# A change to a kernel

A Trainium2 kernel in raw Bass for eight cores. Each change is traced through the code before it is run; then its result is given, and at the end why.

## The inputs

From the reference program:

~~~python
kernel_name = 'mk_seq_postln_d1_jaxref_2048_bf9530'
def setup_inputs(seed: int = 0):
    np.random.seed(seed)
    _w = jnp.asarray
    def _L0_attn_setup():
        import jax, jax.numpy as jnp
        import numpy as np
        D_MODEL = 2048
        N_HEADS = 32
        N_KV_HEADS = 8
        HEAD_DIM = D_MODEL // N_HEADS
        ROPE_THETA = 10000.0
        def _build_rope_cache(seq_len, head_dim, theta):
            half = head_dim // 2
            inv_freq = 1.0 / theta ** (jnp.arange(half, dtype=jnp.float32) / half)
            pos = jnp.arange(seq_len, dtype=jnp.float32)
            freqs = jnp.outer(pos, inv_freq)
            return (jnp.cos(freqs), jnp.sin(freqs))
        def _apply_rope(x, cos, sin):
            x_even = x[..., ::2]
            x_odd = x[..., 1::2]
            c = cos[None, None]
            s = sin[None, None]
            rot_even = x_even * c - x_odd * s
            rot_odd = x_even * s + x_odd * c
            return jnp.stack((rot_even, rot_odd), axis=-1).reshape(x.shape)
        key = jax.random.key(seed)
        k0, k1, k2, k3, k4 = jax.random.split(key, 5)
        B, S = (2, 2048)
        scale = 0.02
        x = jax.random.normal(k0, (B, S, D_MODEL), dtype=jnp.float32)
        Wq = jax.random.normal(k1, (D_MODEL, N_HEADS * HEAD_DIM), dtype=jnp.float32) * scale
        Wk = jax.random.normal(k2, (D_MODEL, N_KV_HEADS * HEAD_DIM), dtype=jnp.float32) * scale
        Wv = jax.random.normal(k3, (D_MODEL, N_KV_HEADS * HEAD_DIM), dtype=jnp.float32) * scale
        Wo = jax.random.normal(k4, (D_MODEL, D_MODEL), dtype=jnp.float32) * scale
        return {'x': x, 'Wq': Wq, 'Wk': Wk, 'Wv': Wv, 'Wo': Wo}
    _L0_attn_in = _L0_attn_setup()
    def _L0_ffn_setup():
        import jax, jax.numpy as jnp
        import numpy as np
        DIM = 2048
        HID = 5632
        ZERO_POINT = 128.0
        def _qlinear(x, wq, scale):
            W = (wq.astype(jnp.float32) - ZERO_POINT) * scale[:, None]
            return jnp.einsum('bsd,hd->bsh', x, W)
        key = jax.random.key(seed)
        ks = jax.random.split(key, 7)
        B, S = (4, 2048)
        sg = jax.random.uniform(ks[1], (HID,)) * (0.02 / np.sqrt(DIM)) + 0.0001
        su = jax.random.uniform(ks[3], (HID,)) * (0.02 / np.sqrt(DIM)) + 0.0001
        sd = jax.random.uniform(ks[5], (DIM,)) * (0.02 / np.sqrt(HID)) + 0.0001
        return {'x': jax.random.normal(ks[0], (B, S, DIM), dtype=jnp.float32), 'wq_gate': jax.random.randint(ks[2], (HID, DIM), 0, 256, dtype=jnp.int32), 's_gate': sg, 'wq_up': jax.random.randint(ks[4], (HID, DIM), 0, 256, dtype=jnp.int32), 's_up': su, 'wq_down': jax.random.randint(ks[6], (DIM, HID), 0, 256, dtype=jnp.int32), 's_down': sd}
    _L0_ffn_in = _L0_ffn_setup()
    _d = {
        "L0_attn_x": _L0_attn_in["x"],
        "L0_attn_Wq": _L0_attn_in["Wq"],
        "L0_attn_Wk": _L0_attn_in["Wk"],
        "L0_attn_Wv": _L0_attn_in["Wv"],
        "L0_attn_Wo": _L0_attn_in["Wo"],
        "L0_ffn_wq_gate": _L0_ffn_in["wq_gate"],
        "L0_ffn_s_gate": _L0_ffn_in["s_gate"],
        "L0_ffn_wq_up": _L0_ffn_in["wq_up"],
        "L0_ffn_s_up": _L0_ffn_in["s_up"],
        "L0_ffn_wq_down": _L0_ffn_in["wq_down"],
        "L0_ffn_s_down": _L0_ffn_in["s_down"],
    }
    _x0 = _d["L0_attn_x"]
    _d["L0_attn_x"] = jax.random.normal(jax.random.fold_in(jax.random.key(seed), 1), (4, 2048, 2048), dtype=_x0.dtype)
    del _x0
    return _d
~~~

## The kernel

This version passes the check below. Parts that the changes do not touch are left out, as marked.

~~~python
import os
import numpy as np
import ml_dtypes
from contextlib import ExitStack
import concourse.bass as bass
import concourse.mybir as mybir
from concourse.bass_utils import run_bass_kernel_spmd
F32 = mybir.dt.float32
BF16 = mybir.dt.bfloat16
I32 = mybir.dt.int32
AF = mybir.ActivationFunctionType
ALU = mybir.AluOpType
B, S, D = 4, 2048, 2048
NHQ, NKV, HD = 32, 8, 64
HID = 5632
THETA = 10000.0
EPS = 1e-5
ND = D // 128
NH = HID // 128
NO = 1024
NT = 8
GRP = 11
NG = NH // GRP
EXPB = -24.0
KB = 1024
_EVEN = [h for h in range(NHQ) if (h // 4) % 2 == 0]
_ODD = [h for h in range(NHQ) if (h // 4) % 2 == 1]
SLOT_HEADS = []
# ... lines 29 to 31 left out
NP = NHQ // 2
UNITS = []
# ... lines 34 to 40 left out
            _o += 512 - 128 * _lo
        UNITS.append((_b, _segs, _us1[0][0] // 2 >= 4 * _b))
NU = len(UNITS)
FIRSTU = [0, 5]
LASTU = [4, 17]
MASKED = [u for u in range(NU) if UNITS[u][2]]
NM = len(MASKED)
R = 8
PV_AT = {6: [0, 1], 7: [2, 3], 8: [4], 12: [5, 6], 13: [7, 8], 14: [9, 10, 11], 16: [12, 13, 14]}
PV_NEXT = [15, 16, 17]
Q_AT = {0: (0, 4), 2: (4, 8), 3: (8, 12), 4: (12, 16), 5: (16, 20), 8: (20, 22), 9: (22, 26), 10: (26, 29),
        11: (29, 32)}
WO_AT = {8: (0, 0, 4), 9: (0, 4, 8), 10: (0, 8, 12), 11: (0, 12, 15), 15: (1, 0, 4), 17: (1, 4, 8)}
WO_FROM = {0: 15, 1: 8}
SEQ = [(0, 0), (1, 0), (0, 1), (1, 1)] + [(c, th) for c in range(2, NH) for th in range(2)]
DONE = [max(q for q, s in enumerate(SEQ) if s[0] == c) + 1 for c in range(NH)]
WBANK = [6, 7, 0, 1, 2, 3, 4, 5]
def _own_positions(half):
    return np.concatenate([np.arange((2 * s + half) * 128, (2 * s + half + 1) * 128) for s in range(NT)])
def build_program():
    nc = bass.Bass("TRN2", target_bir_lowering=False)
    x_d = nc.dram_tensor("x", [4, 128, ND * 512], F32, kind="ExternalInput").ap()
    xt_d = nc.dram_tensor("xt", [NT, 128, D], F32, kind="ExternalInput").ap()
    wq_d = nc.dram_tensor("wq", [16, 128, 2048], F32, kind="ExternalInput").ap()
    wk_d = nc.dram_tensor("wk", [8, 128, 1024], F32, kind="ExternalInput").ap()
    wv_d = nc.dram_tensor("wv", [8, 128, 1024], F32, kind="ExternalInput").ap()
    wo_d = nc.dram_tensor("wo", [4, 128, ND * 512], F32, kind="ExternalInput").ap()
    wg_d = nc.dram_tensor("wg", [NH, 128, 2048], I32, kind="ExternalInput").ap()
    wu_d = nc.dram_tensor("wu", [NH, 128, 2048], I32, kind="ExternalInput").ap()
    wd_d = nc.dram_tensor("wd", [NH, 128, 2048], I32, kind="ExternalInput").ap()
    sg_d = nc.dram_tensor("sg", [128, NH], F32, kind="ExternalInput").ap()
    su_d = nc.dram_tensor("su", [128, NH], F32, kind="ExternalInput").ap()
    sd_d = nc.dram_tensor("sd", [128, D], F32, kind="ExternalInput").ap()
    id_d = nc.dram_tensor("ident", [128, 128], F32, kind="ExternalInput").ap()
    ck_d = nc.dram_tensor("ck", [128, S], F32, kind="ExternalInput").ap()
    sk_d = nc.dram_tensor("sk", [128, S], F32, kind="ExternalInput").ap()
    msk_d = nc.dram_tensor("msk", [128, 256], F32, kind="ExternalInput").ap()
    out_d = nc.dram_tensor("out", [NT, 128, D], F32, kind="ExternalOutput").ap()
    st = ExitStack()
    with st:
        arena = st.enter_context(nc.sbuf_tensor("arena", [128, 206 * KB], mybir.dt.uint8))
        base0 = 16512
        def at(name, off, cols, dt):
            return nc.alloc_sbuf_tensor_at(name, [128, cols], dt, offset=base0 + off)
        def sem(name):
            return st.enter_context(nc.semaphore(name))
# ... lines 87 to 97 left out
        A_ = 6 * KB
        Xf = at("Xf", A_, ND * S, BF16)
        X32 = at("X32", A_, NT * D, F32)
        T_ = A_ + 64 * KB
        Ck = at("Ck", T_, S, F32)
        Sk = at("Sk", T_ + 8 * KB, S, F32)
        K_ = T_ + 16 * KB
        kT = at("kT", K_, 4 * S, BF16)
        SdB = at("SdB", K_ + 8 * KB, D, F32)
        O_ = K_ + 16 * KB
        Wk = at("Wk", O_, ND * 512, BF16)
        Wv = at("Wv", O_ + 16 * KB, ND * 512, BF16)
        AoT = at("AoT", O_, 16 * NO, BF16)
        V_ = O_ + 32 * KB
        Vst = at("Vst", V_, 16 * 768, BF16)
        Xn = [at(f"Xn{i}", V_ + 16 * KB + i * 4 * KB, D, BF16) for i in range(2)]
        At = [at(f"At{i}", V_ + i * 2 * KB, NO, BF16) for i in range(GRP)]
        E_ = V_ + 24 * KB
        ExpT = at("ExpT", E_, R * 1024, BF16)
        Tmp = [at(f"Tmp{i}", E_ + 12 * KB + i * 2 * KB, 512, F32) for i in range(2)]
        L_ = E_ + 16 * KB
        Wq = [at(f"Wq{i}", L_ + (i + 1) * 4 * KB, 2048, BF16) for i in range(3)]
        qT = [at(f"qT{i}", L_ + 16 * KB + i * 2 * KB, NO, BF16) for i in range(2)]
        Sh = [at(f"Sh{i}", L_ + 20 * KB + i * 2 * KB, 512, F32) for i in range(2)]
        T1 = [at(f"T1{i}", L_ + 24 * KB + i * 2 * KB, 512, F32) for i in range(2)]
        Tr = at("Tr", L_ + 28 * KB, 512, F32)
        RB = at("RB", L_ + 30 * KB, 512, F32)
        Xb = at("Xb", L_, ND * NO, BF16)
        Wo = [at(f"Wo{i}", o, ND * 512, BF16) for i, o in enumerate((L_, K_, V_, E_))]
        Wg = [at(f"Wg{i}", o, 2048, BF16) for i, o in enumerate((T_, T_ + 8 * KB, K_))]
        Wu = [at(f"Wu{i}", o + 4 * KB, 2048, BF16) for i, o in enumerate((T_, T_ + 8 * KB, K_))]
        Wd = [at(f"Wd{i}", (O_ + i * 4 * KB) if i < 8 else E_ + (i - 8) * 4 * KB, 2048, BF16)
              for i in range(GRP)]
        with ExitStack() as ps:
            Bk = [ps.enter_context(nc.psum_tensor(f"Bk{i}", [128, 512], F32)) for i in range(8)]
        with ExitStack() as ps:
            Ps = [ps.enter_context(nc.psum_tensor(f"Ps{i}", [128, 1024], F32)) for i in range(2)]
            Po = [ps.enter_context(nc.psum_tensor(f"Po{i}", [128, 512], F32)) for i in range(2)]
            Pq = [ps.enter_context(nc.psum_tensor(f"Pq{i}", [128, 512], F32)) for i in range(2)]
        with ExitStack() as ps:
            Pt = [ps.enter_context(nc.psum_tensor(f"Pt{i}", [128, 1024], BF16)) for i in range(8)]
# ... lines 139 to 144 left out
        s_wq = [sem(f"wq{i}") for i in range(3)]
        s_xt = [sem(f"xt{i}") for i in range(4)]
        s_wo = [sem(f"wo{i}") for i in range(4)]
        s_wg = [sem(f"wg{i}") for i in range(3)]
        s_wu = [sem(f"wu{i}") for i in range(3)]
        s_wd = [sem(f"wd{i}") for i in range(GRP)]
        s_one, s_k, s_v, s_q, s_vcp, s_rope, s_rd = (
            sem(n) for n in ("one", "k", "v", "q", "vcp", "rope", "rd"))
        s_s, s_e, s_m, s_pv, s_qh, s_nt, s_na, s_norm = (
            sem(n) for n in ("s", "e", "m", "pv", "qh", "nt", "na", "norm"))
        s_y, s_res, s_bn, s_ag, s_sq, s_rs, s_nb, s_xn, s_tp, s_xbv, s_xba, s_xf = (
            sem(n) for n in ("y", "res", "bn", "ag", "sq", "rs", "nb", "xn", "tp", "xbv", "xba", "xf"))
        s_dg, s_du, s_dd, s_g, s_u, s_silu, s_a, s_dn, s_tm, s_ev, s_o, s_oh, s_out = (
            sem(n) for n in ("dg", "du", "dd", "g", "u", "silu", "a", "dn", "tm", "ev", "o", "oh", "outs"))
        Xf3 = Xf[:].rearrange("p (d t) -> p d t", t=S)
        def pe_k(t, nb, j, dcs):
            for dc in dcs:
                mm = t.matmul(Bk[j][:], Wk[:, dc * 512 + j * 128: dc * 512 + (j + 1) * 128],
                              Xf[:, dc * S + nb * 512: dc * S + (nb + 1) * 512],
                              start=(dc == 0), stop=(dc == 15))
            return mm
        def pe_v(t, nb, tt, bank, dcs):
            for dc in dcs:
                mm = t.matmul(Bk[bank][:],
                              Xf[:, dc * S + nb * 512 + tt * 128: dc * S + nb * 512 + (tt + 1) * 128],
                              Wv[:, dc * 512:(dc + 1) * 512], start=(dc == 0), stop=(dc == 15))
            return mm
        def pe_q(t, p, b, out, dcs):
            for dc in dcs:
                rhs = Xf[:, dc * S + b * 1024: dc * S + (b + 1) * 1024].rearrange(
                    "p (s c) -> p s c", c=256)[:, :, 0:128]
                mm = t.matmul(out.rearrange("p (s c) -> p s c", c=128),
                              Wq[p % 3][:, dc * 128:(dc + 1) * 128], rhs,
                              start=(dc == 0), stop=(dc == 15))
            return mm
        def pe_kv(t):
            for pc in range(8):
# ... lines 182 to 189 left out
                for tt in range(4):
                    mm = pe_v(t, 0, tt, 4 + tt, dcs)
                    if pc == 7:
                        mm.then_inc(s_v, 1)
            for nb in (1, 2):
                for pc in range(4):
                    t.wait_ge(s_x[4 * (nb - 1) + pc], 16)
                    for tt in range(4):
                        if pc == 0:
                            t.wait_ge(s_vcp, 4 * (nb - 1) + tt + 1)
                        mm = pe_v(t, nb, tt, 4 + tt, range(4 * pc, 4 * pc + 4))
                        if pc == 3:
                            mm.then_inc(s_v, 1)
                for j in range(4):
                    t.wait_ge(s_rope, 3 * (4 * (nb - 1) + j) + 2)
                    pe_k(t, nb, j, range(16)).then_inc(s_k, 1)
            for pc in range(4):
                t.wait_ge(s_x[8 + pc], 16)
            for j in range(4):
                t.wait_ge(s_rope, 3 * (8 + j) + 2)
                pe_k(t, 3, j, range(16)).then_inc(s_k, 1)
            t.wait_ge(s_wq[0], 16)
            for b in range(2):
                t.wait_ge(s_vcp, 8 + b + 1)
                pe_q(t, 0, b, Bk[4 + b][:], range(16)).then_inc(s_q, 1)
            for tt in range(4):
                if tt < 2:
                    t.wait_ge(s_vcp, 8 + 2 + tt + 1)
                else:
                    t.wait_ge(s_rope, 3 * (16 + tt - 2) + 2)
                pe_v(t, 3, tt, (6, 7, 4, 5)[tt], range(16)).then_inc(s_v, 1)
        def act_kv(a):
            a.wait_ge(s_one, 1)
            for kc in range(16):
                bank = 4 + kc % 4 if kc < 12 else (6, 7, 4, 5)[kc - 12]
                a.wait_ge(s_v, kc + 1)
                src = Bk[bank][:].rearrange("p (g e c) -> p g e c", e=2, c=64)
                dst = Vst[:, kc * 768:(kc + 1) * 768].rearrange("p (g e c) -> p g e c", e=3, c=64)
                a.copy(dst[:, :, 0:3:2, :], src).then_inc(s_vcp, 1)
        def dve_rope_in(v, r, src, cos, w):
            if r >= 2:
                v.wait_ge(s_rd, r - 1)
            v.stream_shuffle(Sh[r % 2][:], src, [i ^ 1 for i in range(32)]).then_inc(s_rope, 1)
            v.tensor_tensor(T1[r % 2][:].rearrange("p (s c) -> p s c", c=w),
                            src.rearrange("p (s c) -> p s c", c=w), cos, ALU.mult).then_inc(s_rope, 1)
        def dve_rope_out(v, r, dst, sin, w):
            sh = Sh[r % 2][:].rearrange("p (s c) -> p s c", c=w)
            v.wait_ge(s_rope, 3 * r + 1)
            v.tensor_tensor(sh, sh, sin, ALU.mult).then_inc(s_rope, 1)
            v.wait_ge(s_rope, 3 * r + 3)
            v.tensor_tensor(dst, T1[r % 2][:], Sh[r % 2][:], ALU.add).then_inc(s_rd, 1)
        def dve_q_in(v, p, b, src):
            v.wait_ge(s_q, 2 * p + b + 1)
            cos = Ck[:, b * 1024:(b + 1) * 1024].rearrange("p (s c) -> p s c", c=256)[:, :, 0:128]
            dve_rope_in(v, 16 + 2 * p + b, src, cos, 128)
        def dve_q_out(v, p, b):
            sin = Sk[:, b * 1024:(b + 1) * 1024].rearrange("p (s c) -> p s c", c=256)[:, :, 0:128]
            if p >= 2:
                v.wait_ge(s_s, NU * (p - 1))
            dve_rope_out(v, 16 + 2 * p + b, qT[p % 2][:, b * 512:(b + 1) * 512], sin, 128)
        def dve_kv(v):
            v.memset(Vst[:].rearrange("p (k e c) -> p k e c", e=3, c=64)[:, :, 1:2, :],
                     1.0).then_inc(s_one, 1)
            for r in range(16):
                nb, j = r // 4, r % 4
                if j == 0:
                    v.wait_ge(s_tab[nb], 32)
                v.wait_ge(s_k, r + 1)
                cos = Ck[:, nb * 512:(nb + 1) * 512].rearrange("p (s c) -> p s c", c=512)
                sin = Sk[:, nb * 512:(nb + 1) * 512].rearrange("p (s c) -> p s c", c=512)
                dve_rope_in(v, r, Bk[j][:], cos, 512)
                dve_rope_out(v, r, kT[:, j * S + nb * 512: j * S + (nb + 1) * 512], sin, 512)
            for b in range(2):
                dve_q_in(v, 0, b, Bk[4 + b][:])
                dve_q_out(v, 0, b)
        def pe_scores(t, p, u):
            b, segs, masked = UNITS[u]
            n, gp = NU * p + u, p // 4
            if n >= 2:
                t.wait_ge(s_e, n - 1)
            if u in FIRSTU:
                t.wait_ge(s_rd, 16 + 2 * p + b + 1)
            for kc, lo, o, w in segs:
                for e in range(2):
                    mm = t.matmul(Ps[n % 2][:, e * 512 + o: e * 512 + o + w],
                                  kT[64 * e:64 * e + 64, gp * S + kc * 128: gp * S + (kc + 1) * 128],
                                  qT[p % 2][64 * e:64 * e + 64, b * 512 + lo * 128:(b + 1) * 512],
                                  start=True, stop=True)
            mm.then_inc(s_s, 1)
        def pe_pv(t, p, units):
            gp = p // 4
            for e in range(2):
                for u in units:
                    b, segs, masked = UNITS[u]
                    n = NU * p + u
                    if e == 0:
                        t.wait_ge(s_e, n + 1)
                    if e == 0 and masked:
                        t.wait_ge(s_m, NM * p + MASKED.index(u) + 1)
                    if u in FIRSTU and p + b >= 1:
                        t.wait_ge((s_na, s_norm)[e], 2 * p + b)
                    for kc, lo, o, w in segs:
                        c = (n % R) * 1024 + e * 512 + o
                        v0 = kc * 768 + gp * 192 + 64 * e
                        mm = t.matmul(Po[e][:, lo * 128:512], Vst[:, v0:v0 + 128], ExpT[:, c:c + w],
                                      start=(u in FIRSTU), stop=(u in LASTU and kc == segs[-1][0]))
                    if e == 1:
                        mm.then_inc(s_pv, 1)
        def pe_q_half(t, p, n):
            turn, dc = n // 16, n % 16
            for r in range(2):
                b = r ^ turn
                rows = slice(64 * r, 64 * r + 64)
                rhs = Xf[rows, dc * S + b * 1024: dc * S + (b + 1) * 1024].rearrange(
                    "p (s c) -> p s c", c=256)[:, :, 0:128]
                mm = t.matmul(Pq[b][:].rearrange("p (s c) -> p s c", c=128),
                              Wq[p % 3][rows, dc * 128:(dc + 1) * 128], rhs,
                              start=(n == 0), stop=(n == 31))
            return mm
        def pe_attn(t):
            t.wait_ge(s_vcp, 16)
            for p in range(NP):
                for u in range(NU):
                    pe_scores(t, p, u)
                    if u == 1 and p >= 1:
                        pe_pv(t, p - 1, PV_NEXT)
                    if u in PV_AT:
                        pe_pv(t, p, PV_AT[u])
                    if u in Q_AT and p < NP - 1:
                        lo, hi = Q_AT[u]
                        if lo == 0:
                            t.wait_ge(s_wq[(p + 1) % 3], 16 * ((p + 1) // 3 + 1))
                            if p >= 1:
                                t.wait_ge(s_rope, 3 * (16 + 2 * p + 1) + 2)
                        if lo == 16:
                            t.wait_ge(s_qh, p + 1)
                        for n in range(lo, hi):
                            mm = pe_q_half(t, p + 1, n)
                        if hi == 16:
                            mm.then_inc(s_qh, 1)
                        if hi == 32:
                            mm.then_inc(s_q, 2)
                    if u in WO_AT and p == NP - 1:
                        if u == 8:
                            t.wait_ge(s_wo[0], 16)
                            t.wait_ge(s_rope, 3 * 48)
                        tt, lo, hi = WO_AT[u]
                        pe_wo_tile(t, 0, tt, range(lo, hi))
            pe_pv(t, NP - 1, PV_NEXT)
        def act_attn(a):
            for p in range(NP):
                for u in range(NU):
                    n = NU * p + u
                    a.wait_ge(s_s, n + 1)
                    if n >= R:
                        a.wait_ge(s_pv, n - R + 1)
                    a.activation(ExpT[:, (n % R) * 1024:(n % R + 1) * 1024], Ps[n % 2][:],
                                 AF.Exp, bias=np.float32(EXPB), scale=np.float32(0.125)).then_inc(s_e, 1)
        def dve_mask(v, p, u):
            b, segs, masked = UNITS[u]
            n = NU * p + u
            v.wait_ge(s_e, n + 1)
            parts = ExpT[:, (n % R) * 1024:(n % R + 1) * 1024].rearrange("p (e i c) -> p e i c", e=2, c=128)
            odd = [kc % 2 for kc, lo, o, w in segs]
            if len(segs) == 1:
                parts = parts[:, :, 0:1, :]
                m = Msk[:, odd[0] * 128:odd[0] * 128 + 128].unsqueeze(1).unsqueeze(1).to_broadcast([128, 2, 1, 128])
            elif odd[0] == odd[1]:
                parts = parts[:, :, 0:4:3, :]
                m = Msk[:, odd[0] * 128:odd[0] * 128 + 128].unsqueeze(1).unsqueeze(1).to_broadcast([128, 2, 2, 128])
            else:
                parts = parts[:, :, 0:3:2, :]
                m = Msk[:].rearrange("p (i c) -> p i c", c=128).unsqueeze(1).to_broadcast([128, 2, 2, 128])
            v.tensor_tensor(parts, parts, m, ALU.mult).then_inc(s_m, 1)
        def dve_norm(v, p, b):
            it = 2 * p + b
            v.wait_ge(s_pv, NU * p + LASTU[b] + 1)
            if it >= 1:
                v.wait_ge(s_norm, it)
            v.transpose(Tr[0:64, :], Po[0][64:128, :]).then_inc(s_nt, 1)
            v.transpose(Tr[64:128, :], Po[1][0:64, :]).then_inc(s_nt, 1)
            v.wait_ge(s_nt, 4 * it + 2)
            v.reciprocal(R16[:], Tr[:].rearrange("p (j c) -> p j c", c=32)[:, :, 0:1]).then_inc(s_nt, 1)
            v.wait_ge(s_nt, 4 * it + 3)
            v.transpose(RB[:].rearrange("p (j c) -> p j c", c=32),
                        R16[:].unsqueeze(2).to_broadcast([128, 16, 32])).then_inc(s_nt, 1)
            o = p * NO + b * 512
            v.wait_ge(s_nt, 4 * it + 4)
            v.tensor_tensor(AoT[0:64, o:o + 512], Po[0][0:64, :], RB[0:64, :], ALU.mult).then_inc(s_na, 1)
            v.tensor_tensor(AoT[64:128, o:o + 512], Po[1][64:128, :], RB[64:128, :],
                            ALU.mult).then_inc(s_norm, 1)
        def dve_attn(v):
            v.wait_ge(s_const, 32)
            for p in range(NP):
                dve_mask(v, p, 0)
                if p >= 1:
                    dve_norm(v, p - 1, 1)
                for u in range(1, 5):
                    dve_mask(v, p, u)
                dve_norm(v, p, 0)
                if p < NP - 1:
                    dve_q_in(v, p + 1, 0, Pq[0][:])
                    dve_q_out(v, p + 1, 0)
                dve_mask(v, p, 13)
                dve_mask(v, p, 14)
                if p < NP - 1:
                    dve_q_in(v, p + 1, 1, Pq[1][:])
                for u in range(15, 18):
                    dve_mask(v, p, u)
                if p < NP - 1:
                    dve_q_out(v, p + 1, 1)
            dve_norm(v, NP - 1, 1)
        def pe_tr(t, tt):
            t.wait_ge(s_xn, tt + 1)
            for hf in range(2):
                bank = WBANK[(tt - hf) % 8]
                if hf == 1 and tt == 0:
                    t.wait_ge(s_res, 24)
                if hf == 1 and tt >= 1:
                    t.wait_ge(s_xbv, tt)
                for i in range(8):
                    dc = 8 * hf + i
                    mm = t.transpose(Pt[bank][:, i * 128:(i + 1) * 128],
                                     Xn[tt % 2][:, dc * 128:(dc + 1) * 128], Ident[:])
                mm.then_inc(s_tp, 1)
        def pe_wo_tile(t, fq, tt, dcs):
            for dc in dcs:
                mm = t.matmul(Bk[WBANK[tt]][:], AoT[:, dc * NO + tt * 128: dc * NO + (tt + 1) * 128],
                              Wo[fq][:, dc * 512:(dc + 1) * 512], start=(dc == 0), stop=(dc == 15))
            return mm
        def pe_wo(t):
            t.wait_ge(s_const, 32)
            for k in range(32):
                fq, tt = k // 8, k % 8
                if tt == 0:
                    t.wait_ge(s_wo[fq], 16)
                if k == 0:
                    t.wait_ge(s_norm, 31)
                if k == 2:
                    t.wait_ge(s_e, NU * NP)
                if k == 4:
                    t.wait_ge(s_norm, 32)
                if fq >= 1:
                    t.wait_ge(s_res, k - 7)
                if k == 31:
                    t.wait_ge(s_xba, 1)
                pe_wo_tile(t, fq, tt, range(WO_FROM.get(k, 0), 16)).then_inc(s_y, 1)
                if fq == 3 and tt >= 2:
                    pe_tr(t, tt - 2)
        def act_wo(a):
            for tt in range(NT):
                if tt >= 2:
                    act_xb(a, tt - 2)
                a.wait_ge(s_ag, tt + 1)
                a.activation(Sd1[:, tt:tt + 1], Mv[:, 2 * tt + 1:2 * tt + 2], AF.Sqrt,
                             bias=np.float32(EPS), scale=np.float32(1.0)).then_inc(s_sq, 1)
                a.wait_ge(s_nb, tt + 1)
                if tt >= 2:
                    a.wait_ge(s_tp, 2 * (tt - 1))
                if tt == 0:
                    a.wait_ge(s_y, 24)
                a.activation(Xn[tt % 2][:], X32[:, tt * D:(tt + 1) * D], AF.Identity,
                             bias=Nb[:, tt:tt + 1], scale=Rstd[:, tt:tt + 1]).then_inc(s_xn, 1)
            act_xb(a, 6)
            act_xb(a, 7)
        def act_xb(a, tt):
            a.wait_ge(s_tp, 2 * tt + 2)
            a.copy(Xb[:].rearrange("p (d t) -> p d t", t=NO)[:, 8:16, tt * 128:(tt + 1) * 128],
                   Pt[WBANK[(tt - 1) % 8]][:].rearrange("p (d t) -> p d t", t=128)).then_inc(s_xba, 1)
        def dve_xb(v, tt):
            v.wait_ge(s_tp, 2 * tt + 1)
            v.tensor_copy(Xb[:].rearrange("p (d t) -> p d t", t=NO)[:, 0:8, tt * 128:(tt + 1) * 128],
                          Pt[WBANK[tt]][:].rearrange("p (d t) -> p d t", t=128)).then_inc(s_xbv, 1)
        def dve_stats(v, n, tt, fq):
            k = 32 * n + 4 * tt + fq
            v.bn_stats(Stat[:, (4 * tt + fq) * 6:(4 * tt + fq + 1) * 6],
                       X32[:, tt * D + fq * 512: tt * D + (fq + 1) * 512]).then_inc(s_bn, 1)
        def dve_mean(v, n, tt, count):
            v.wait_ge(s_bn, count)
            v.bn_aggr(Mv[:, 2 * tt:2 * tt + 2],
                      Stat[:, 24 * tt:24 * tt + 24]).then_inc(s_ag, 1)
        def dve_rstd(v, n, tt):
            v.wait_ge(s_sq, 8 * n + tt + 1)
            v.reciprocal(Rstd[:, tt:tt + 1], Sd1[:, tt:tt + 1]).then_inc(s_rs, 1)
            v.wait_ge(s_rs, 8 * n + tt + 1)
            v.scalar_tensor_tensor(Nb[:, tt:tt + 1], Mv[:, 2 * tt:2 * tt + 1], -1.0,
                                   Rstd[:, tt:tt + 1], ALU.mult, ALU.mult).then_inc(s_nb, 1)
        def dve_deq(v, w, s_w, n, s_done):
            v.wait_ge(s_w, 16 * n)
            v.tensor_scalar(w[:], w[:], -128.0, 0.0, ALU.add, ALU.add).then_inc(s_done, 1)
        def dve_deq_gu(v, c):
            dve_deq(v, Wg[c % 3], s_wg[c % 3], c // 3 + 1, s_dg)
            dve_deq(v, Wu[c % 3], s_wu[c % 3], c // 3 + 1, s_du)
# ... lines 483 to 616 left out
        def _(t):
            pe_kv(t)
            pe_attn(t)
            pe_wo(t)
            pe_ffn(t)
        @block.scalar
        def _(a):
            act_kv(a)
            act_attn(a)
            act_wo(a)
            act_ffn(a)
        @block.vector
        def _(v):
            dve_kv(v)
            dve_attn(v)
            dve_wo(v)
            dve_ffn(v)
        @block.gpsimd
        def _(g):
# ... lines 636 to 641 left out
            for nb in range(1, 4):
                for pc in range(4):
                    g.dma_start(Xf3[:, 4 * pc:4 * pc + 4, nb * 512:(nb + 1) * 512],
                                x_d[nb, :, pc * 2048:(pc + 1) * 2048].rearrange("p (d t) -> p d t", t=512)
                                ).then_inc(s_x[4 * (nb - 1) + pc], 16)
            g.dma_start(Msk[:], msk_d).then_inc(s_const, 16)
            g.dma_start(Ident[:], id_d).then_inc(s_const, 16)
            for p in range(NP):
                if p >= 3:
                    g.wait_ge(s_q, 2 * (p - 2))
                g.dma_start(Wq[p % 3][:], wq_d[p]).then_inc(s_wq[p % 3], 16)
            g.wait_ge(s_q, 32)
            g.dma_start(Wo[0][:], wo_d[0]).then_inc(s_wo[0], 16)
            g.wait_ge(s_s, NU * NP)
            g.dma_start(Wo[1][:], wo_d[1]).then_inc(s_wo[1], 16)
            g.wait_ge(s_pv, NU * NP)
            g.dma_start(Wo[2][:], wo_d[2]).then_inc(s_wo[2], 16)
            g.dma_start(Wo[3][:], wo_d[3]).then_inc(s_wo[3], 16)
            for c in range(3):
                if c == 0:
                    g.wait_ge(s_rd, 48)
                elif c == 2:
                    g.wait_ge(s_y, 16)
                g.dma_start(Wg[c][:], wg_d[c]).then_inc(s_wg[c], 16)
                g.dma_start(Wu[c][:], wu_d[c]).then_inc(s_wu[c], 16)
            g.wait_ge(s_y, 32)
            for c in range(NH):
                if c >= 1:
# ... lines 670 to 707 left out
def _place(out, core, o):
    out[core // 2, _own_positions(core % 2), :] = np.asarray(o, np.float32).reshape(NO, D)
def _rope_tables(positions):
    half = 32
    inv = (1.0 / THETA ** (np.arange(half, dtype=np.float32) / half)).astype(np.float32)
    pos = np.asarray(positions, dtype=np.float32)
# ... lines 714 to 716 left out
    C = np.repeat(c, 2, axis=0)
    Sm = np.stack([-s, s], 1).reshape(64, -1)
    return np.ascontiguousarray(np.tile(C, (2, 1))), np.ascontiguousarray(np.tile(Sm, (2, 1)))
_PROG_CACHE = {}
def kernel(L0_attn_x, L0_attn_Wq, L0_attn_Wk, L0_attn_Wv, L0_attn_Wo,
# ... lines 722 to 724 left out
    Wq = np.asarray(L0_attn_Wq, np.float32)
    Wk = np.asarray(L0_attn_Wk, np.float32)
    Wv = np.asarray(L0_attn_Wv, np.float32)
    Wo = np.asarray(L0_attn_Wo, np.float32)
# ... lines 729 to 735 left out
    consts = {
# ... lines 737 to 747 left out
        "sd": np.ascontiguousarray(np.tile(s_d[None, :], (128, 1))),
# ... lines 749 to 752 left out
    for core in range(8):
# ... lines 754 to 771 left out
    for core in range(8):
# ... lines 773 to 775 left out
~~~

## The check

Each version is built for the chip and then run in the instruction-level simulator with its race detector on. The run must end, and the outputs must be finite and agree with the reference within bounds. A version can fail by a data race, a semaphore race, a deadlock, NaN or inf, wrong values, a read of memory that it has not written, or a refusal by the build. The simulator fills memory that was never written with NaN and refuses most reads of bytes that still belong to an earlier tile. The race detector takes semaphore waits and drains, with what follows from them, as order. Queue order serves between TensorE's matmuls and transposes, except in the row-tile case below; on another engine it does not order a compute instruction's write after an earlier compute instruction's read, whatever the distance. It also counts as data races, when nothing orders them, two engines on one PSUM bank and 32-partition quadrant, reads included; two matmuls from different row tiles of one tiling mode into one bank and quadrant; and two Pool instructions in which different Q7 cores both read or both write the same 16 partitions, the cores being counted from each operand's start partition. A wait on an engine's compute instruction covers its earlier compute instructions. Most reads of SBUF or PSUM bytes last written under another tensor's name are refused, padding included.

## Change 1, to the kernel above

~~~diff
--- before.py
+++ after.py
@@ -41,17 +41,32 @@
             _o += 512 - 128 * _lo
         UNITS.append((_b, _segs, _us1[0][0] // 2 >= 4 * _b))
 NU = len(UNITS)
-FIRSTU = [0, 5]
-LASTU = [4, 17]
+BLOCK = [range(0, 5), range(5, 18)]
 MASKED = [u for u in range(NU) if UNITS[u][2]]
 NM = len(MASKED)
 R = 8
-PV_AT = {6: [0, 1], 7: [2, 3], 8: [4], 12: [5, 6], 13: [7, 8], 14: [9, 10, 11], 16: [12, 13, 14]}
-PV_NEXT = [15, 16, 17]
-Q_AT = {0: (0, 4), 2: (4, 8), 3: (8, 12), 4: (12, 16), 5: (16, 20), 8: (20, 22), 9: (22, 26), 10: (26, 29),
-        11: (29, 32)}
-WO_AT = {8: (0, 0, 4), 9: (0, 4, 8), 10: (0, 8, 12), 11: (0, 12, 15), 15: (1, 0, 4), 17: (1, 4, 8)}
-WO_FROM = {0: 15, 1: 8}
+PV_AT = {0: (1, (13, 14)), 1: (1, (15, 16, 17)), 2: (0, (15, 16, 17)), 6: (0, (0, 1)), 7: (1, (0, 1, 2)),
+         8: (0, (2, 3, 4)), 9: (1, (3, 4)), 11: (1, (5,)), 13: (0, (5, 6, 7, 8)), 14: (1, (6, 7, 8)),
+         15: (1, (9, 10, 11, 12)), 16: (0, (9, 10, 11, 12, 13, 14))}
+Q_AT = {0: (0, 3), 1: (3, 4), 2: (4, 5), 3: (5, 8), 4: (8, 12), 5: (12, 16), 6: (16, 19), 8: (19, 20),
+        9: (20, 22), 10: (22, 25), 11: (25, 29), 12: (29, 32)}
+Q_FIRST = (8, 11)
+WO_AT = {4: (0, 4), 5: (4, 8), 6: (8, 11), 8: (11, 12), 9: (12, 14), 10: (14, 17), 11: (17, 21), 12: (21, 24),
+         13: (24, 25), 14: (25, 26), 17: (26, 30)}
+def _pv_order():
+    order = []
+    for p in range(NP + 1):
+        for u in sorted(PV_AT):
+            turn, units = PV_AT[u]
+            pp = p - 1 if units[0] > u else p
+            if 0 <= pp < NP:
+                order += [(pp, w, turn) for w in units]
+    return order
+PV_ORDER = _pv_order()
+PV_POS = {k: i for i, k in enumerate(PV_ORDER)}
+PV_UNIT = {(p, u): 1 + max(PV_POS[p, u, k] for k in range(2)) for p in range(NP) for u in range(NU)}
+PV_BLOCK = {(p, b): max(PV_UNIT[p, u] for u in BLOCK[b]) for p in range(NP) for b in range(2)}
+PV_FIRST = {(p, b): min(PV_POS[p, u, k] for u in BLOCK[b] for k in range(2)) for p in range(NP) for b in range(2)}
 SEQ = [(0, 0), (1, 0), (0, 1), (1, 1)] + [(c, th) for c in range(2, NH) for th in range(2)]
 DONE = [max(q for q, s in enumerate(SEQ) if s[0] == c) + 1 for c in range(NH)]
 WBANK = [6, 7, 0, 1, 2, 3, 4, 5]
@@ -120,10 +135,13 @@
         qT = [at(f"qT{i}", L_ + 16 * KB + i * 2 * KB, NO, BF16) for i in range(2)]
         Sh = [at(f"Sh{i}", L_ + 20 * KB + i * 2 * KB, 512, F32) for i in range(2)]
         T1 = [at(f"T1{i}", L_ + 24 * KB + i * 2 * KB, 512, F32) for i in range(2)]
+        Pc = [at(f"Pc{i}", L_ + i * 2 * KB, 512, F32) for i in range(2)]
         Tr = at("Tr", L_ + 28 * KB, 512, F32)
         RB = at("RB", L_ + 30 * KB, 512, F32)
         Xb = at("Xb", L_, ND * NO, BF16)
-        Wo = [at(f"Wo{i}", o, ND * 512, BF16) for i, o in enumerate((L_, K_, V_, E_))]
+        Woa = [at(f"Woa{i}", o, 12 * 512, BF16) for i, o in enumerate((L_ + 4 * KB, K_, V_, E_))]
+        Wob = [at(f"Wob{i}", o, 4 * 512, BF16)
+               for i, o in enumerate((L_ + 24 * KB, K_ + 12 * KB, V_ + 12 * KB, E_ + 12 * KB))]
         Wg = [at(f"Wg{i}", o, 2048, BF16) for i, o in enumerate((T_, T_ + 8 * KB, K_))]
         Wu = [at(f"Wu{i}", o + 4 * KB, 2048, BF16) for i, o in enumerate((T_, T_ + 8 * KB, K_))]
         Wd = [at(f"Wd{i}", (O_ + i * 4 * KB) if i < 8 else E_ + (i - 8) * 4 * KB, 2048, BF16)
@@ -145,13 +163,14 @@
         s_wq = [sem(f"wq{i}") for i in range(3)]
         s_xt = [sem(f"xt{i}") for i in range(4)]
         s_wo = [sem(f"wo{i}") for i in range(4)]
+        s_wob = [sem(f"wob{i}") for i in range(4)]
         s_wg = [sem(f"wg{i}") for i in range(3)]
         s_wu = [sem(f"wu{i}") for i in range(3)]
         s_wd = [sem(f"wd{i}") for i in range(GRP)]
-        s_one, s_k, s_v, s_q, s_vcp, s_rope, s_rd = (
-            sem(n) for n in ("one", "k", "v", "q", "vcp", "rope", "rd"))
-        s_s, s_e, s_m, s_pv, s_qh, s_nt, s_na, s_norm = (
-            sem(n) for n in ("s", "e", "m", "pv", "qh", "nt", "na", "norm"))
+        s_one, s_k, s_v, s_q, s_vcp, s_sh, s_t1, s_ss, s_rd = (
+            sem(n) for n in ("one", "k", "v", "q", "vcp", "sh", "t1", "ss", "rd"))
+        s_s, s_e, s_m, s_pv, s_qh, s_wh, s_po, s_nt, s_norm = (
+            sem(n) for n in ("s", "e", "m", "pv", "qh", "wh", "po", "nt", "norm"))
         s_y, s_res, s_bn, s_ag, s_sq, s_rs, s_nb, s_xn, s_tp, s_xbv, s_xba, s_xf = (
             sem(n) for n in ("y", "res", "bn", "ag", "sq", "rs", "nb", "xn", "tp", "xbv", "xba", "xf"))
         s_dg, s_du, s_dd, s_g, s_u, s_silu, s_a, s_dn, s_tm, s_ev, s_o, s_oh, s_out = (
@@ -201,12 +220,12 @@
                         if pc == 3:
                             mm.then_inc(s_v, 1)
                 for j in range(4):
-                    t.wait_ge(s_rope, 3 * (4 * (nb - 1) + j) + 2)
+                    t.wait_ge(s_t1, 4 * (nb - 1) + j + 1)
                     pe_k(t, nb, j, range(16)).then_inc(s_k, 1)
             for pc in range(4):
                 t.wait_ge(s_x[8 + pc], 16)
             for j in range(4):
-                t.wait_ge(s_rope, 3 * (8 + j) + 2)
+                t.wait_ge(s_t1, 8 + j + 1)
                 pe_k(t, 3, j, range(16)).then_inc(s_k, 1)
             t.wait_ge(s_wq[0], 16)
             for b in range(2):
@@ -216,7 +235,7 @@
                 if tt < 2:
                     t.wait_ge(s_vcp, 8 + 2 + tt + 1)
                 else:
-                    t.wait_ge(s_rope, 3 * (16 + tt - 2) + 2)
+                    t.wait_ge(s_t1, 16 + tt - 2 + 1)
                 pe_v(t, 3, tt, (6, 7, 4, 5)[tt], range(16)).then_inc(s_v, 1)
         def act_kv(a):
             a.wait_ge(s_one, 1)
@@ -229,24 +248,28 @@
         def dve_rope_in(v, r, src, cos, w):
             if r >= 2:
                 v.wait_ge(s_rd, r - 1)
-            v.stream_shuffle(Sh[r % 2][:], src, [i ^ 1 for i in range(32)]).then_inc(s_rope, 1)
+            v.stream_shuffle(Sh[r % 2][:], src, [i ^ 1 for i in range(32)]).then_inc(s_sh, 1)
             v.tensor_tensor(T1[r % 2][:].rearrange("p (s c) -> p s c", c=w),
-                            src.rearrange("p (s c) -> p s c", c=w), cos, ALU.mult).then_inc(s_rope, 1)
-        def dve_rope_out(v, r, dst, sin, w):
+                            src.rearrange("p (s c) -> p s c", c=w), cos, ALU.mult).then_inc(s_t1, 1)
+        def dve_rope_sin(v, r, sin, w):
             sh = Sh[r % 2][:].rearrange("p (s c) -> p s c", c=w)
-            v.wait_ge(s_rope, 3 * r + 1)
-            v.tensor_tensor(sh, sh, sin, ALU.mult).then_inc(s_rope, 1)
-            v.wait_ge(s_rope, 3 * r + 3)
-            v.tensor_tensor(dst, T1[r % 2][:], Sh[r % 2][:], ALU.add).then_inc(s_rd, 1)
+            v.wait_ge(s_sh, r + 1)
+            v.tensor_tensor(sh, sh, sin, ALU.mult).then_inc(s_ss, 1)
+        def rope_add(eng, r, dst):
+            eng.wait_ge(s_t1, r + 1)
+            eng.wait_ge(s_ss, r + 1)
+            eng.tensor_tensor(dst, T1[r % 2][:], Sh[r % 2][:], ALU.add).then_inc(s_rd, 1)
         def dve_q_in(v, p, b, src):
             v.wait_ge(s_q, 2 * p + b + 1)
             cos = Ck[:, b * 1024:(b + 1) * 1024].rearrange("p (s c) -> p s c", c=256)[:, :, 0:128]
             dve_rope_in(v, 16 + 2 * p + b, src, cos, 128)
-        def dve_q_out(v, p, b):
+        def dve_q_sin(v, p, b):
             sin = Sk[:, b * 1024:(b + 1) * 1024].rearrange("p (s c) -> p s c", c=256)[:, :, 0:128]
+            dve_rope_sin(v, 16 + 2 * p + b, sin, 128)
+        def q_add(eng, p, b):
             if p >= 2:
-                v.wait_ge(s_s, NU * (p - 1))
-            dve_rope_out(v, 16 + 2 * p + b, qT[p % 2][:, b * 512:(b + 1) * 512], sin, 128)
+                eng.wait_ge(s_s, NU * (p - 1))
+            rope_add(eng, 16 + 2 * p + b, qT[p % 2][:, b * 512:(b + 1) * 512])
         def dve_kv(v):
             v.memset(Vst[:].rearrange("p (k e c) -> p k e c", e=3, c=64)[:, :, 1:2, :],
                      1.0).then_inc(s_one, 1)
@@ -258,16 +281,18 @@
                 cos = Ck[:, nb * 512:(nb + 1) * 512].rearrange("p (s c) -> p s c", c=512)
                 sin = Sk[:, nb * 512:(nb + 1) * 512].rearrange("p (s c) -> p s c", c=512)
                 dve_rope_in(v, r, Bk[j][:], cos, 512)
-                dve_rope_out(v, r, kT[:, j * S + nb * 512: j * S + (nb + 1) * 512], sin, 512)
+                dve_rope_sin(v, r, sin, 512)
+                rope_add(v, r, kT[:, j * S + nb * 512: j * S + (nb + 1) * 512])
             for b in range(2):
                 dve_q_in(v, 0, b, Bk[4 + b][:])
-                dve_q_out(v, 0, b)
+                dve_q_sin(v, 0, b)
+                q_add(v, 0, b)
         def pe_scores(t, p, u):
             b, segs, masked = UNITS[u]
             n, gp = NU * p + u, p // 4
             if n >= 2:
                 t.wait_ge(s_e, n - 1)
-            if u in FIRSTU:
+            if u == BLOCK[b][0]:
                 t.wait_ge(s_rd, 16 + 2 * p + b + 1)
             for kc, lo, o, w in segs:
                 for e in range(2):
@@ -276,25 +301,29 @@
                                   qT[p % 2][64 * e:64 * e + 64, b * 512 + lo * 128:(b + 1) * 512],
                                   start=True, stop=True)
             mm.then_inc(s_s, 1)
-        def pe_pv(t, p, units):
+        def pe_pv(t, p, turn, units):
             gp = p // 4
-            for e in range(2):
-                for u in units:
-                    b, segs, masked = UNITS[u]
-                    n = NU * p + u
-                    if e == 0:
-                        t.wait_ge(s_e, n + 1)
-                    if e == 0 and masked:
+            for u in units:
+                b, segs, masked = UNITS[u]
+                n, pos = NU * p + u, PV_POS[p, u, turn]
+                if pos >= 1 and PV_ORDER[pos - 1][2] != turn:
+                    t.wait_ge(s_pv, pos)
+                if pos < PV_POS[p, u, 1 - turn]:
+                    t.wait_ge(s_e, n + 1)
+                    if masked:
                         t.wait_ge(s_m, NM * p + MASKED.index(u) + 1)
-                    if u in FIRSTU and p + b >= 1:
-                        t.wait_ge((s_na, s_norm)[e], 2 * p + b)
-                    for kc, lo, o, w in segs:
+                if pos == PV_FIRST[p, b] and p + b >= 1:
+                    t.wait_ge(s_po, 2 * (2 * p + b))
+                for kc, lo, o, w in segs:
+                    for r in range(2):
+                        e = r ^ turn
+                        rows = slice(64 * r, 64 * r + 64)
                         c = (n % R) * 1024 + e * 512 + o
                         v0 = kc * 768 + gp * 192 + 64 * e
-                        mm = t.matmul(Po[e][:, lo * 128:512], Vst[:, v0:v0 + 128], ExpT[:, c:c + w],
-                                      start=(u in FIRSTU), stop=(u in LASTU and kc == segs[-1][0]))
-                    if e == 1:
-                        mm.then_inc(s_pv, 1)
+                        mm = t.matmul(Po[e][:, lo * 128:512], Vst[rows, v0:v0 + 128], ExpT[rows, c:c + w],
+                                      start=(pos == PV_FIRST[p, b]),
+                                      stop=(pos + 1 == PV_BLOCK[p, b] and kc == segs[-1][0]))
+                mm.then_inc(s_pv, 1)
         def pe_q_half(t, p, n):
             turn, dc = n // 16, n % 16
             for r in range(2):
@@ -306,43 +335,63 @@
                               Wq[p % 3][rows, dc * 128:(dc + 1) * 128], rhs,
                               start=(n == 0), stop=(n == 31))
             return mm
+        def pe_q_step(t, p, lo, hi):
+            if lo == 0:
+                t.wait_ge(s_wq[p % 3], 16 * (p // 3 + 1))
+                if p >= 2:
+                    t.wait_ge(s_t1, 16 + 2 * p)
+            for n in range(lo, hi):
+                if n == 16:
+                    t.wait_ge(s_qh, p)
+                mm = pe_q_half(t, p, n)
+                if n == 15:
+                    mm.then_inc(s_qh, 1)
+                if n == 31:
+                    mm.then_inc(s_q, 2)
+        def pe_wo_half(t, n):
+            turn, dc = n // 15, n % 15
+            if n == 0:
+                t.wait_ge(s_wo[0], 16)
+                t.wait_ge(s_t1, 48)
+                t.wait_ge(s_norm, 28)
+            if n == 12:
+                t.wait_ge(s_wob[0], 16)
+            if n == 14:
+                t.wait_ge(s_norm, 29)
+            if n == 15:
+                t.wait_ge(s_wh, 1)
+            for r in range(2):
+                tt = r ^ turn
+                rows = slice(64 * r, 64 * r + 64)
+                mm = t.matmul(Bk[WBANK[tt]][:], AoT[rows, dc * NO + tt * 128: dc * NO + (tt + 1) * 128],
+                              wo_rows(0, dc)[rows, :], start=(n == 0), stop=False)
+            if n % 15 == 14:
+                mm.then_inc(s_wh, 1)
         def pe_attn(t):
             t.wait_ge(s_vcp, 16)
-            for p in range(NP):
+            for p in range(NP + 1):
                 for u in range(NU):
-                    pe_scores(t, p, u)
-                    if u == 1 and p >= 1:
-                        pe_pv(t, p - 1, PV_NEXT)
+                    if p < NP:
+                        pe_scores(t, p, u)
+                    if u in Q_FIRST and p < NP - 1:
+                        pe_q_step(t, p + 1, *Q_AT[u])
                     if u in PV_AT:
-                        pe_pv(t, p, PV_AT[u])
-                    if u in Q_AT and p < NP - 1:
-                        lo, hi = Q_AT[u]
-                        if lo == 0:
-                            t.wait_ge(s_wq[(p + 1) % 3], 16 * ((p + 1) // 3 + 1))
-                            if p >= 1:
-                                t.wait_ge(s_rope, 3 * (16 + 2 * p + 1) + 2)
-                        if lo == 16:
-                            t.wait_ge(s_qh, p + 1)
-                        for n in range(lo, hi):
-                            mm = pe_q_half(t, p + 1, n)
-                        if hi == 16:
-                            mm.then_inc(s_qh, 1)
-                        if hi == 32:
-                            mm.then_inc(s_q, 2)
+                        turn, units = PV_AT[u]
+                        pp = p - 1 if units[0] > u else p
+                        if 0 <= pp < NP:
+                            pe_pv(t, pp, turn, units)
+                    if u in Q_AT and u not in Q_FIRST and p < NP - 1:
+                        pe_q_step(t, p + 1, *Q_AT[u])
                     if u in WO_AT and p == NP - 1:
-                        if u == 8:
-                            t.wait_ge(s_wo[0], 16)
-                            t.wait_ge(s_rope, 3 * 48)
-                        tt, lo, hi = WO_AT[u]
-                        pe_wo_tile(t, 0, tt, range(lo, hi))
-            pe_pv(t, NP - 1, PV_NEXT)
+                        for n in range(*WO_AT[u]):
+                            pe_wo_half(t, n)
         def act_attn(a):
             for p in range(NP):
                 for u in range(NU):
                     n = NU * p + u
                     a.wait_ge(s_s, n + 1)
                     if n >= R:
-                        a.wait_ge(s_pv, n - R + 1)
+                        a.wait_ge(s_pv, PV_UNIT[(n - R) // NU, (n - R) % NU])
                     a.activation(ExpT[:, (n % R) * 1024:(n % R + 1) * 1024], Ps[n % 2][:],
                                  AF.Exp, bias=np.float32(EXPB), scale=np.float32(0.125)).then_inc(s_e, 1)
         def dve_mask(v, p, u):
@@ -361,44 +410,74 @@
                 parts = parts[:, :, 0:3:2, :]
                 m = Msk[:].rearrange("p (i c) -> p i c", c=128).unsqueeze(1).to_broadcast([128, 2, 2, 128])
             v.tensor_tensor(parts, parts, m, ALU.mult).then_inc(s_m, 1)
-        def dve_norm(v, p, b):
+        def dve_release(v, p, b):
             it = 2 * p + b
-            v.wait_ge(s_pv, NU * p + LASTU[b] + 1)
+            v.wait_ge(s_pv, PV_BLOCK[p, b])
             if it >= 1:
                 v.wait_ge(s_norm, it)
-            v.transpose(Tr[0:64, :], Po[0][64:128, :]).then_inc(s_nt, 1)
-            v.transpose(Tr[64:128, :], Po[1][0:64, :]).then_inc(s_nt, 1)
+            for e in range(2):
+                v.tensor_copy(Pc[e][:], Po[e][:]).then_inc(s_po, 1)
+        def dve_recip(v, p, b):
+            it = 2 * p + b
+            v.wait_ge(s_po, 2 * it + 2)
+            v.transpose(Tr[0:64, :], Pc[0][64:128, :]).then_inc(s_nt, 1)
+            v.transpose(Tr[64:128, :], Pc[1][0:64, :]).then_inc(s_nt, 1)
             v.wait_ge(s_nt, 4 * it + 2)
             v.reciprocal(R16[:], Tr[:].rearrange("p (j c) -> p j c", c=32)[:, :, 0:1]).then_inc(s_nt, 1)
             v.wait_ge(s_nt, 4 * it + 3)
             v.transpose(RB[:].rearrange("p (j c) -> p j c", c=32),
                         R16[:].unsqueeze(2).to_broadcast([128, 16, 32])).then_inc(s_nt, 1)
+        def norm_mul(eng, p, b):
+            it = 2 * p + b
             o = p * NO + b * 512
-            v.wait_ge(s_nt, 4 * it + 4)
-            v.tensor_tensor(AoT[0:64, o:o + 512], Po[0][0:64, :], RB[0:64, :], ALU.mult).then_inc(s_na, 1)
-            v.tensor_tensor(AoT[64:128, o:o + 512], Po[1][64:128, :], RB[64:128, :],
-                            ALU.mult).then_inc(s_norm, 1)
+            eng.wait_ge(s_po, 2 * it + 2)
+            eng.wait_ge(s_nt, 4 * it + 4)
+            eng.tensor_tensor(AoT[0:64, o:o + 512], Pc[0][0:64, :], RB[0:64, :], ALU.mult)
+            eng.tensor_tensor(AoT[64:128, o:o + 512], Pc[1][64:128, :], RB[64:128, :],
+                              ALU.mult).then_inc(s_norm, 1)
         def dve_attn(v):
             v.wait_ge(s_const, 32)
             for p in range(NP):
                 dve_mask(v, p, 0)
+                dve_mask(v, p, 1)
                 if p >= 1:
-                    dve_norm(v, p - 1, 1)
-                for u in range(1, 5):
+                    dve_release(v, p - 1, 1)
+                    dve_recip(v, p - 1, 1)
+                for u in range(2, 5):
                     dve_mask(v, p, u)
-                dve_norm(v, p, 0)
+                dve_release(v, p, 0)
+                dve_recip(v, p, 0)
                 if p < NP - 1:
                     dve_q_in(v, p + 1, 0, Pq[0][:])
-                    dve_q_out(v, p + 1, 0)
                 dve_mask(v, p, 13)
+                if p < NP - 1:
+                    dve_q_sin(v, p + 1, 0)
                 dve_mask(v, p, 14)
                 if p < NP - 1:
                     dve_q_in(v, p + 1, 1, Pq[1][:])
                 for u in range(15, 18):
                     dve_mask(v, p, u)
                 if p < NP - 1:
-                    dve_q_out(v, p + 1, 1)
-            dve_norm(v, NP - 1, 1)
+                    dve_q_sin(v, p + 1, 1)
+            dve_release(v, NP - 1, 1)
+            dve_recip(v, NP - 1, 1)
+            norm_mul(v, NP - 1, 1)
+        def pool_attn(g):
+            for p in range(NP):
+                if p >= 1:
+                    g.wait_ge(s_rd, 16 + 2 * p + 2)
+                    norm_mul(g, p - 1, 1)
+                if p < NP - 1:
+                    g.wait_ge(s_q, 2 * (p + 2))
+                    if p + 4 < NP:
+                        g.dma_start(Wq[(p + 4) % 3][:], wq_d[p + 4]).then_inc(s_wq[(p + 4) % 3], 16)
+                    if p == NP - 2:
+                        g.dma_start(Woa[0][:], wo_d[0, :, 0:12 * 512]).then_inc(s_wo[0], 16)
+                norm_mul(g, p, 0)
+                if p < NP - 1:
+                    g.wait_ge(s_norm, 2 * p + 1)
+                    q_add(g, p + 1, 0)
+                    q_add(g, p + 1, 1)
         def pe_tr(t, tt):
             t.wait_ge(s_xn, tt + 1)
             for hf in range(2):
@@ -412,10 +491,12 @@
                     mm = t.transpose(Pt[bank][:, i * 128:(i + 1) * 128],
                                      Xn[tt % 2][:, dc * 128:(dc + 1) * 128], Ident[:])
                 mm.then_inc(s_tp, 1)
+        def wo_rows(fq, dc):
+            return Woa[fq][:, dc * 512:(dc + 1) * 512] if dc < 12 else Wob[fq][:, (dc - 12) * 512:(dc - 11) * 512]
         def pe_wo_tile(t, fq, tt, dcs):
             for dc in dcs:
                 mm = t.matmul(Bk[WBANK[tt]][:], AoT[:, dc * NO + tt * 128: dc * NO + (tt + 1) * 128],
-                              Wo[fq][:, dc * 512:(dc + 1) * 512], start=(dc == 0), stop=(dc == 15))
+                              wo_rows(fq, dc), start=(dc == 0), stop=(dc == 15))
             return mm
         def pe_wo(t):
             t.wait_ge(s_const, 32)
@@ -423,8 +504,10 @@
                 fq, tt = k // 8, k % 8
                 if tt == 0:
                     t.wait_ge(s_wo[fq], 16)
+                    t.wait_ge(s_wob[fq], 16)
                 if k == 0:
                     t.wait_ge(s_norm, 31)
+                    t.wait_ge(s_wh, 2)
                 if k == 2:
                     t.wait_ge(s_e, NU * NP)
                 if k == 4:
@@ -433,7 +516,7 @@
                     t.wait_ge(s_res, k - 7)
                 if k == 31:
                     t.wait_ge(s_xba, 1)
-                pe_wo_tile(t, fq, tt, range(WO_FROM.get(k, 0), 16)).then_inc(s_y, 1)
+                pe_wo_tile(t, fq, tt, range(15 if k < 2 else 0, 16)).then_inc(s_y, 1)
                 if fq == 3 and tt >= 2:
                     pe_tr(t, tt - 2)
         def act_wo(a):
@@ -646,17 +729,20 @@
                                 ).then_inc(s_x[4 * (nb - 1) + pc], 16)
             g.dma_start(Msk[:], msk_d).then_inc(s_const, 16)
             g.dma_start(Ident[:], id_d).then_inc(s_const, 16)
-            for p in range(NP):
-                if p >= 3:
-                    g.wait_ge(s_q, 2 * (p - 2))
+            for p in range(4):
+                if p == 3:
+                    g.wait_ge(s_q, 2)
                 g.dma_start(Wq[p % 3][:], wq_d[p]).then_inc(s_wq[p % 3], 16)
-            g.wait_ge(s_q, 32)
-            g.dma_start(Wo[0][:], wo_d[0]).then_inc(s_wo[0], 16)
+            pool_attn(g)
+            g.wait_ge(s_rd, 48)
+            g.dma_start(Wob[0][:], wo_d[0, :, 12 * 512:]).then_inc(s_wob[0], 16)
             g.wait_ge(s_s, NU * NP)
-            g.dma_start(Wo[1][:], wo_d[1]).then_inc(s_wo[1], 16)
-            g.wait_ge(s_pv, NU * NP)
-            g.dma_start(Wo[2][:], wo_d[2]).then_inc(s_wo[2], 16)
-            g.dma_start(Wo[3][:], wo_d[3]).then_inc(s_wo[3], 16)
+            g.dma_start(Woa[1][:], wo_d[1, :, 0:12 * 512]).then_inc(s_wo[1], 16)
+            g.dma_start(Wob[1][:], wo_d[1, :, 12 * 512:]).then_inc(s_wob[1], 16)
+            g.wait_ge(s_pv, len(PV_ORDER))
+            for fq in (2, 3):
+                g.dma_start(Woa[fq][:], wo_d[fq, :, 0:12 * 512]).then_inc(s_wo[fq], 16)
+                g.dma_start(Wob[fq][:], wo_d[fq, :, 12 * 512:]).then_inc(s_wob[fq], 16)
             for c in range(3):
                 if c == 0:
                     g.wait_ge(s_rd, 48)
~~~

### Trace

1. The diff in order.
 - Schedule tables: BLOCK, PV_AT as (turn, units), Q_AT, Q_FIRST, WO_AT, PV_ORDER, PV_POS, PV_UNIT, PV_BLOCK, PV_FIRST.
 - Buffers: Pc0/1 at L_..L_+4 KB; Wo split into Woa (12 KB) and Wob (4 KB).
 - Semaphores: s_wob, s_wh, s_po, s_sh, s_t1, s_ss added; s_rope, s_na removed.
 - Rope split into in, sin and add; the add for pairs 1..15 moves to Pool.
 - pe_pv: 64-row halves into Po[r ^ turn]. Wo tiles 0 and 1: halves too.
 - Normalisation: PSUM copied to Pc, reciprocal on DVE, multiplication on Pool (last one on DVE).
 - Wq, Woa and Wob DMAs reordered around pool_attn.

2. Units. Seven lines of the table are unseen, but widths 512,512,384,384,256,256,128,128 give 2560 = 5·512 for b=0, and eight more full units for b=1. This fits the old FIRSTU [0,5], LASTU [4,17]. Units 0 and 5 are thus one 512-column segment each, so `start=(pos == PV_FIRST[p, b])` clears each Po bank once.

3. Does PV_AT give each unit both turns? Turn 0: u6 (0,1), u8 (2,3,4), u13 (5..8), u16 (9..14), next u2 (15..17). Turn 1: u7 (0,1,2), u9 (3,4), u11 (5), u14 (6,7,8), u15 (9..12), next u0 (13,14), next u1 (15..17). That is 18 and 18, 36 per pair, 576 in all. Po[0] gets rows 0–63 in turn 0 and 64–127 in turn 1; Po[1] the reverse. The sum is complete. `stop` falls on the last position of each block for both e.

4. Two row tiles in one bank: the Trainium skill's PSUM page says different row tiles must not write one bank at once. Each change of turn runs `t.wait_ge(s_pv, pos)`, and pos increments mean that every earlier position ended. Without a change of turn (u2 to u6, u9 to u11, u14 to u15) each bank keeps its row tile. Closed. The q halves wait `s_qh >= p` at n=16; the Wo halves wait `s_wh >= 1` at n=15, and pe_wo k=0 waits 2.

5. ExpT ring, R=8. Can PE starve? Scores at u need exp u-2, which needs unit u-10 finished at an earlier slot. u=1 needs 9 of the previous pair (u16); u=5 needs 13 (u0); u=7 needs 15 (u2); u=12 needs 2 (u8); u=13 needs 3 (u9); u=15 needs 5 (u13); u=17 needs 7 (u14). All precede. For PV itself: u16 uses unit 14, whose exp needs unit 6 (u14); u8 uses unit 4, needing 14 (u0); u1 uses 17, needing 9 (u16). None blocks. The first of the two turns waits s_e and s_m; the second follows on the same queue.

6. Po release. First position of (p,0), at u6, waits s_po 4p, given by dve_release(p-1,1), whose PV ends at u2. First of (p,1), at u11, waits 4p+2, from dve_release(p,0), which needs PV_BLOCK (u9), masks 2–4 and s_norm 2p. That last is Pool's norm_mul(p-1,1), which waits s_rd 16+2p+2, made by q_add(p,1) one trip earlier. Masks 0 and 1 precede the release, so u6 has them; mask 2 comes after release(p-1,1), before u7 needs it and with only u2 behind it. No cycle.

7. Pool trip p=0: s_q >= 4 comes at PE u12; Wq[4%3=1] is then free; norm_mul(0,0) needs s_po 2, s_nt 4; q_add(1,0) needs s_t1, s_ss 19. PE pair 1 u0 needs s_rd 19, met. Trip 15: s_rd 48, norm_mul(14,1), then norm_mul(15,0). PE at p=15, u9 stops at n=12 for s_wob[0], issued only after pool_attn. Does Pool then need a later PE instruction? norm_mul(15,0) needs PV (3,4), placed at u9 before the Wo step, so no.

8. Q7 cores. The GPSIMD page says consecutive Pool instructions do not order the cores. norm_mul's second half starts at partition 64 on 64 partitions, so its cores differ from those a 128-partition q_add uses there. `g.wait_ge(s_norm, 2 * p + 1)` stands before the q_adds, and `g.wait_ge(s_rd, 16 + 2 * p + 2)` before the next norm_mul; both are exact counts of the last instruction. Consecutive norm_muls, and both q_adds, use the same cores on the same partitions. All operands are SBUF. The uncounted first multiply is covered by the second's increment.

9. Two engines increment one semaphore. s_rd: DVE makes 1..18; Pool's first (r=18) waits s_t1 19, a DVE instruction after the r=17 add. s_norm: Pool makes 31; DVE's 32nd follows dve_release(15,1), which waits s_norm 31. Increments are therefore ordered.

10. Buffer reuse. Pc is rewritten after s_norm >= it, hence after Pool's reads; Tr, R16 and RB by the same wait. Sh and T1 slot r waits s_rd r-1, so reader r-2 is done. qT waits s_s 18(p-1). Pc's region lies below Wq at L_+4 KB, disjoint from the printed live tensors; Xb comes after s_norm 32 through PE.

11. Weights. Woa0 at L_+4..16 KB over Wq, loaded after s_q 32: all q reads done. Wob0 at L_+24..28 KB over T1, after s_rd 48. Woa/Wob 1–3 cover the same 16 KB as the old Wo. Slices are 6144 and 2048 columns, matching. Casting DMAs remain on Pool. Wq DMAs: 0..3 then p+4 for p=0..11 reaches 15.

12. Wo halves: n=0..29 contiguous in WO_AT. n=0 waits s_t1 48 (Pq banks 6, 7 read) and s_norm 28 (dc 0..13); n=14 waits 29; pe_wo's dc=15 waits 31. Only tiles 0 and 1, in b=0 columns, are touched. Start occurs once per bank.

13. DVE legality: transposes now read one SBUF input; norm_mul's inputs share a quadrant; tensor_copy reads one PSUM operand. The new dict names are all module-level.

14. Left out: the sync block, dve_wo and the FFN bodies; a use there of a removed semaphore cannot be seen and is not guessed at. The riskiest new access is the second-turn PV write from the other row tile into Po, closed by `t.wait_ge(s_pv, pos)`; next, the Pool core change, closed by the s_norm and s_rd waits. No fault was met, so the version is expected to pass.

Verdict before the run: it passes the check (chance of passing: 85 in 100).

### Result

The version passed the check.

## Why change 1 passed

A near version failed with a data race:

~~~text
RaceCondition: Serialization hazard (Pool instruction with Q7 core 0 reading SBUF partitions 64-79 then Pool instruction with Q7 core 4 reading SBUF partitions 64-79): the earlier instruction is Pool instruction #49 and engine Pool is only synchronized with Pool instructions through #4 when the current instruction issues; two Q7 cores both reading, or both writing, the same 16 SBUF partitions at the same time can corrupt data and hang the Pool engine (seen on trn2 hardware). Make the Pool engine wait for the earlier instruction's completion before it issues the current one.
Earlier instruction:
[cut]
~~~

From that version to this one:

~~~diff
--- before.py
+++ after.py
@@ -466,4 +466,5 @@
             for p in range(NP):
                 if p >= 1:
+                    g.wait_ge(s_rd, 16 + 2 * p + 2)
                     norm_mul(g, p - 1, 1)
                 if p < NP - 1:
@@ -475,4 +476,5 @@
                 norm_mul(g, p, 0)
                 if p < NP - 1:
+                    g.wait_ge(s_norm, 2 * p + 1)
                     q_add(g, p + 1, 0)
                     q_add(g, p + 1, 1)
~~~

The place most likely to break is Pool switching between two partition layouts. The deciding rule comes from the check and the message: Q7 cores are counted from each operand's start partition, and two cores may not both read, or both write, the same 16 partitions unordered. The GPSIMD page adds that consecutive Pool instructions are no barrier.

`norm_mul`'s second multiply reads `Pc[1][64:128, :]` and `RB[64:128, :]`, so core 0 serves partitions 64–79. `q_add` reads all 128 partitions of `T1` and `Sh`, so core 4 serves them. The message gives core 0, then core 4, both reading 64–79: likely `norm_mul(g, p, 0)` followed by `q_add(g, p + 1, 0)`. That add's own waits, `s_t1`, `s_ss` and `s_s`, do not follow from the multiply. `g.wait_ge(s_norm, 2 * p + 1)` closes it: multiply `it = 2p` brings `s_norm` to exactly 2p+1.

The reverse turn is `q_add(p,1)`, then `norm_mul(p-1,1)`. The multiply's PV ends at u=2 of pair p, before `pe_scores` waits for `q_add(p,1)` at u=5. `g.wait_ge(s_rd, 16 + 2 * p + 2)` closes it. Removing either wait alone is not run.

On a chip. No chip run of this version is shown, and a pass in the simulator leaves that open.

The trace in hindsight. The forecast was right. Step 8 decided it: it saw the different cores, both layout switches and both exact counts. Step 4's list of neighbours without a change of turn, "(u2 to u6, u9 to u11, u14 to u15)", omits u0 to u1, both turn 1; the conclusion holds there too. Step 14 ranked the PV row tiles above the Pool cores, while the near version broke at the Pool cores. Step 2 rests on left-out lines for the unit widths, and step 14 leaves the sync block, `dve_wo` and the FFN bodies open; the pass settles these for the checker.

To carry over. When elementwise work moves to Pool, count the Q7 cores from each operand's start partition; where a half-height instruction at partition 64 meets a full-height one, look for a wait on the earlier one's completion in both directions.
